# Graph aggregation, depthwise convolution and top-16 attention layer with residuals

A Trainium2 kernel in raw Bass, and a series of changes to it. Each change is traced through the code, then its result is given.

The kernel takes 128 entries two at a time: per pair it normalises, mixes tokens by the adjacency, adds a residual, normalises again, applies a three-tap convolution, and runs eight-head attention that keeps the 16 largest logits of each row. `turns` emits the same software-pipelined turn on five engines, with unrolled turns at both ends and a rolled loop of four turns between; within one turn the stages work on different pairs. The tensor engine fills five `ring` banks in the order of `CHUNKS`, and `wait_bank` makes it wait for the chunk that held the bank before; logits go to `L` and transposed probabilities to `PT`. Scalar and vector engines split the `z`, `qk`, `v`, `o` and `PT` results into high and low float16 halves, and GpSimd computes normalisation scales and some low halves. Counting semaphores order everything, and the target of a wait inside a turn is computed from the turn number by `T.count`, or by `T.dma` for the transfers.

## The inputs

The reference program's inputs, by name, type and shape:

~~~text
x: float32 [128, 128, 512]
adj: int32 [128, 128]
L0_gnn_W: float32 [512, 1024]
L0_gnn_b: float32 [512]
L0_ffn_pos_w: float32 [512, 1, 3]
L0_ffn_pos_b: float32 [512]
L0_ffn_qkv_w: float32 [1536, 512]
L0_ffn_qkv_b: float32 [1536]
L0_ffn_wo_w: float32 [512, 512]
L0_ffn_wo_b: float32 [512]
~~~

## The kernel

This version passes the check below.

~~~python
from contextlib import ExitStack
import concourse.bass as bass
from concourse import mybir
F32, F16, I32 = mybir.dt.float32, mybir.dt.float16, mybir.dt.int32
ALU = mybir.AluOpType
ACT = mybir.ActivationFunctionType
AX = mybir.AxisListType
P = 128
D = 512
CT = D // P
ITEMS = 2
PAIRS = P // ITEMS
HEADS = 8
DH = D // HEADS
PH = HEADS // 2
TOPK = 16
EPS = 1e-5
WS = 64.0
LOGIT = float(D) ** -0.5 / (WS * WS)
TAKEN = -3.0e38
RING = 5
UNROLL = 4
FIRST, LAST = 2, PAIRS - 3
LOOPS = (LAST - FIRST + 1) // UNROLL
class Turn:
    def __init__(self, i, t):
        self.i, self.t, self.rolled = i, t, not isinstance(i, int)
    def has(self, d):
        return self.rolled or 0 <= self.t + d < PAIRS
    def count(self, per, events):
        const = per * self.t + events
        if not self.rolled:
            return const
        assert const > 0
        return self.i * (per * UNROLL) + const
    def dma(self, d):
        const = 16 * ((self.t + d) // UNROLL + 1)
        if not self.rolled:
            return const
        return self.i * 16 + const
    def slot(self, d, n):
        return (self.t + d) % n
def wait(eng, sem, value):
    if not isinstance(value, int) or value > 0:
        eng.wait_ge(sem, value)
CHUNKS = ([("z", j) for j in range(4)] + [("qk", 0), ("o", 0), ("v", 0), ("v", 1)]
          + [("qk", 1), ("o", 1), ("w", 0)]
          + [("qk", 2), ("o", 2), ("w", 1)]
          + [("qk", 3), ("o", 3), ("out", 0), ("y", 0), ("y", 1), ("out", 1)])
assert len(CHUNKS) % RING == 0
def chunk_exists(T, kind, j):
    return T.has({"z": 1, "w": 1, "y": 1, "qk": 0, "v": 0, "out": -1, "o": 0 if j >= 2 else -1}[kind])
def turns(engine, emit):
    for t in range(-2, FIRST):
        emit(Turn(0, t))
    with engine.Fori(0, LOOPS) as i:
        for t in range(FIRST, FIRST + UNROLL):
            emit(Turn(i, t))
    for t in range(FIRST + UNROLL * LOOPS, PAIRS + 1):
        emit(Turn(0, t))
def build(nc, x, adj, adj_t, gnn_wt, gnn_b, pos_w, pos_b, qkv_wt, qk_b, v_b, wo_wt, wo_b, out):
    ctx = ExitStack()
    with ctx:
        def sb(name, shape, dt=F32):
            return ctx.enter_context(nc.sbuf_tensor(name, shape, dt))
        def sem(name):
            return ctx.enter_context(nc.semaphore(name))
        stage = [sb(f"stage{i}", [P, 4 * D]) for i in range(2)]
        gw = [sb(f"gw_{n}", [P, 2 * CT, D], F16) for n in ("hi", "lo")]
        qkvw = [sb(f"qkvw_{n}", [P, CT, 3 * D], F16) for n in ("hi", "lo")]
        wow = [sb(f"wow_{n}", [P, CT, D], F16) for n in ("hi", "lo")]
        adj_i = sb("adj_i", [P, P], I32)
        adjt_i = sb("adjt_i", [P, P], I32)
        adj_f = sb("adj_f", [P, P])
        deg = sb("deg", [P, 1])
        mix = sb("mix", [P, 2 * P], F16)
        ident = sb("ident", [P, P])
        eps_c = sb("eps_c", [P, ITEMS])
        half_c = sb("half_c", [P, ITEMS])
        zero_c = sb("zero_c", [P, ITEMS])
        posw = sb("posw", [P, CT, 3])
        w1p = sb("w1p", [P, CT])
        posb = sb("posb", [P, CT])
        qkb = sb("qkb", [P, 2 * CT])
        vb = sb("vb", [P, CT])
        vb_wide = sb("vb_wide", [P, CT, P])
        degb = sb("degb", [P, D])
        outb = sb("outb", [P, D])
        X = [sb(f"X{i}", [P, ITEMS, D]) for i in range(UNROLL)]
        st1 = sb("st1", [P, ITEMS, 6])
        mv1 = sb("mv1", [P, ITEMS, 2])
        ve1, rstd1, nm1, shift1 = (sb(n, [P, ITEMS]) for n in ("ve1", "rstd1", "nm1", "shift1"))
        st2 = sb("st2", [P, ITEMS, 6])
        mv2 = sb("mv2", [P, ITEMS, 2])
        ve2, rstd2, nm2, shift2 = (sb(n, [P, ITEMS]) for n in ("ve2", "rstd2", "nm2", "shift2"))
        xn = sb("xn", [P, ITEMS, D])
        xh, xl = sb("xh", [P, ITEMS, D], F16), sb("xl", [P, ITEMS, D], F16)
        zh, zl = (sb(n, [P, 4, 4 * P], F16) for n in ("zh", "zl"))
        y = sb("y", [P, ITEMS, D])
        t = sb("t", [P, CT, ITEMS, P])
        ph = [sb(f"ph{i}", [P, CT, ITEMS, P], F16) for i in range(2)]
        pl = [sb(f"pl{i}", [P, CT, ITEMS, P], F16) for i in range(2)]
        vh = [sb(f"vh{i}", [P, ITEMS, D], F16) for i in range(2)]
        vl = [sb(f"vl{i}", [P, ITEMS, D], F16) for i in range(2)]
        qh, ql = (sb(n, [P, 2, ITEMS, P], F16) for n in ("qh", "ql"))
        M = sb("M", [P, 4, P])
        m16 = sb("m16", [P, 4, TOPK])
        d16 = sb("d16", [P, 4, TOPK])
        e16 = sb("e16", [P, 4, TOPK])
        s4, ln4, b4 = (sb(n, [P, 4]) for n in ("s4", "ln4", "b4"))
        E = sb("E", [P, 4, P])
        Pm = sb("Pm", [P, 4, P])
        th, tl = (sb(n, [P, 4, P], F16) for n in ("th", "tl"))
        oh = [sb(f"oh{i}", [P, PH, ITEMS, P], F16) for i in range(2)]
        ol = [sb(f"ol{i}", [P, PH, ITEMS, P], F16) for i in range(2)]
        ring = [ctx.enter_context(nc.psum_tensor(f"ring{i}", [P, D], F32)) for i in range(RING)]
        L = [ctx.enter_context(nc.psum_tensor(f"L{i}", [P, ITEMS, P], F32)) for i in range(2)]
        PT = ctx.enter_context(nc.psum_tensor("PT", [P, 4, P], F32))
        w_load = [sem(f"w_load{i}") for i in range(2)]
        c_load = sem("c_load")
        w_hi = sem("w_hi")
        w_lo = sem("w_lo")
        p_set = sem("p_set")
        v_set = sem("v_set")
        bias_mm = sem("bias_mm")
        ready = sem("ready")
        loaded = [sem(f"loaded{i}") for i in range(UNROLL)]
        stored = [sem(f"stored{i}") for i in range(UNROLL)]
        stat1 = sem("stat1")
        scale1 = sem("scale1")
        xn_done = sem("xn_done")
        xl_done = sem("xl_done")
        xdb_done = sem("xdb_done")
        z_mm, z_hi, z_lo = sem("z_mm"), sem("z_hi"), sem("z_lo")
        w_mm, x1_done = sem("w_mm"), sem("x1_done")
        stat2 = sem("stat2")
        scale2 = sem("scale2")
        y_done = sem("y_done")
        xb_done = sem("xb_done")
        y_mm, tap1 = sem("y_mm"), sem("tap1")
        conv = sem("conv")
        p_hi, p_lo = sem("p_hi"), sem("p_lo")
        v_mm, v_hi, v_lo = sem("v_mm"), sem("v_hi"), sem("v_lo")
        qk_mm, qk_hi, qk_lo = sem("qk_mm"), sem("qk_hi"), sem("qk_lo")
        l_mm = sem("l_mm")
        top = sem("top")
        d_done, e16_done, s_done, ln_done, b_done = (sem(n) for n in
                                                     ("d_done", "e16_done", "s_done", "ln_done", "b_done"))
        e_done, p_done = sem("e_done"), sem("p_done")
        t_mm, t_hi, t_lo = sem("t_mm"), sem("t_hi"), sem("t_lo")
        o_mm, o_hi, o_lo = sem("o_mm"), sem("o_hi"), sem("o_lo")
        out_mm, out_done = sem("out_mm"), sem("out_done")
        passed = sem("passed")
        pe_passed = sem("pe_passed")
        def freed(T, kind, j):
            return {"z": lambda: (z_lo, T.count(4, 4 + j + 1)),
                    "qk": lambda: (qk_lo, T.count(4, j + 1)),
                    "o": lambda: (o_lo, T.count(4, j - 2 + 1)),
                    "v": lambda: (v_lo, T.count(2, j + 1)),
                    "w": lambda: (x1_done, T.count(2, 2 + j + 1)),
                    "out": lambda: (out_done, T.count(2, -2 + j + 1)),
                    "y": lambda: (conv, T.count(8, 8 + 4 * (j + 1)))}[kind]()
        def bank(kind, j):
            return ring[CHUNKS.index((kind, j)) % RING]
        def wait_bank(T, pe, kind, j):
            n = CHUNKS.index((kind, j)) - RING
            while True:
                B = Turn(T.i, T.t + n // len(CHUNKS))
                if B.t < -1 and not B.rolled:
                    return
                before = CHUNKS[n % len(CHUNKS)]
                if chunk_exists(B, *before):
                    wait(pe, *freed(B, *before))
                    return
                n -= RING
        blocks = [(gnn_wt[:, 0:CT, :], [w[:, 0:CT, :] for w in gw]),
                  (gnn_wt[:, CT:2 * CT, :], [w[:, CT:2 * CT, :] for w in gw])]
        blocks += [(qkv_wt[:, :, D * j:D * (j + 1)], [w[:, :, D * j:D * (j + 1)] for w in qkvw]) for j in range(3)]
        blocks += [(wo_wt[:, :, :], [w[:, :, :] for w in wow])]
        NB = len(blocks)
        def staged(n):
            return stage[n % 2][:, :].rearrange("p (a b) -> p a b", b=D)
        smalls = [(adj_i[:, :], adj), (adjt_i[:, :], adj_t), (posw[:, :, :], pos_w), (posb[:, :], pos_b),
                  (qkb[:, :], qk_b), (vb[:, :], v_b), (degb[:, :], gnn_b.to_broadcast((P, D))),
                  (outb[:, :], wo_b.to_broadcast((P, D)))]
        block = ctx.enter_context(nc.Block())
        @block.sync
        def _(sp):
            def load(T, d):
                if not T.has(d):
                    return
                if T.rolled or T.has(d - UNROLL):
                    wait(sp, stored[T.slot(d, UNROLL)], T.dma(d - UNROLL))
                sp.dma_start(X[T.slot(d, UNROLL)][:, :, :], entries(x, T, d)).then_inc(loaded[T.slot(d, UNROLL)], 16)
            def entries(array, T, d):
                a = array.rearrange("(u b) k d -> u k b d", b=ITEMS)
                return a[T.i * UNROLL + (T.t + d)]
            for dst, src in smalls:
                sp.dma_start(dst, src).then_inc(c_load, 16)
            for n, (src, _) in enumerate(blocks):
                if n >= 2:
                    sp.wait_ge(w_lo, n - 1)
                if n == NB - 1:
                    sp.wait_ge(w_lo, n)
                sp.dma_start(staged(n), src).then_inc(w_load[n % 2], 16)
            def turn(T):
                load(T, 2)
                if T.has(-1):
                    wait(sp, out_done, T.count(2, 0))
                    sp.dma_start(entries(out, T, -1), X[T.slot(-1, UNROLL)][:, :, :])\
                        .then_inc(stored[T.slot(-1, UNROLL)], 16)
            turns(sp, turn)
            for j in range(UNROLL):
                sp.wait_ge(stored[j], 16 * (PAIRS // UNROLL))
        @block.tensor
        def _(pe):
            mm = nc.tensor.matmul
            pe.wait_ge(v_set, 2)
            pe.wait_ge(w_load[(NB - 1) % 2], 16 * ((NB + 1) // 2))
            wo_f = staged(NB - 1)
            for c in range(CT):
                last = mm(ring[0][:, :], vb_wide[:, c, :], wo_f[:, c, :], start=c == 0, stop=c == CT - 1)
            last.then_inc(bias_mm, 1)
            pe.wait_ge(ready, 1)
            def three(dst, a, b, first, last):
                mm(dst, a[0], b[0], start=first, stop=False)
                mm(dst, a[0], b[1], start=False, stop=False)
                return mm(dst, a[1], b[0], start=False, stop=last)
            def mix_tokens(T, j):
                item, half = divmod(j, 2)
                if j == 0:
                    wait(pe, xl_done, T.count(1, 2))
                wait_bank(T, pe, "z", j)
                dst = bank("z", j)[:, :].rearrange("p (a b) -> p a b", a=2)
                for a in range(2):
                    c = 2 * half + a
                    mm(dst[:, a, :], xh[:, item, c * P:(c + 1) * P], mix[:, :], start=True, stop=False)
                    last = mm(dst[:, a, :], xl[:, item, c * P:(c + 1) * P], mix[:, :], start=False, stop=True)
                last.then_inc(z_mm, 1)
            def graph_weights(T, item):
                wait(pe, z_lo, T.count(4, 4 + 2 * item + 2))
                wait_bank(T, pe, "w", item)
                for n in range(2 * CT):
                    side, c = divmod(n, CT)
                    col = (c % 2) * 2 * P + side * P
                    lhs = [z[:, 2 * item + c // 2, col:col + P] for z in (zh, zl)]
                    last = three(bank("w", item)[:, :], lhs, [w[:, n, :] for w in gw], n == 0, n == 2 * CT - 1)
                last.then_inc(w_mm, 1)
            def turn_y(T, j):
                wait(pe, y_done, T.count(2, 4))
                wait_bank(T, pe, "y", j)
                dst = bank("y", j)[:, :].rearrange("p (a i k) -> p a i k", a=2, i=ITEMS)
                for a in range(2):
                    for item in range(ITEMS):
                        c = 2 * j + a
                        last = nc.tensor.transpose(dst[:, a, item, :], y[:, item, c * P:(c + 1) * P], ident[:, :])
                last.then_inc(y_mm, 1)
            def values(T, item):
                wait(pe, p_lo, T.count(2, 2))
                wait_bank(T, pe, "v", item)
                s = T.slot(0, 2)
                for c in range(CT):
                    last = three(bank("v", item)[:, :], [a[s][:, c, item, :] for a in (ph, pl)],
                                 [w[:, c, 2 * D:3 * D] for w in qkvw], c == 0, c == CT - 1)
                last.then_inc(v_mm, 1)
            def queries_keys(T, f):
                wait(pe, p_lo, T.count(2, 2))
                wait_bank(T, pe, "qk", f)
                s = T.slot(0, 2)
                for side in range(2):
                    col = side * D + f * P
                    for c in range(CT):
                        last = three(bank("qk", f)[:, side * 2 * P:(side + 1) * 2 * P],
                                     [w[:, c, col:col + P] for w in qkvw],
                                     [a[s][:, c, :, :] for a in (ph, pl)], c == 0, c == CT - 1)
                last.then_inc(qk_mm, 1)
            def logits(T, f):
                wait(pe, e_done, T.count(4, f))
                wait(pe, qk_lo, T.count(4, f + 1))
                if T.rolled:
                    pe.sem_inc(pe_passed, 1)
                for item in range(ITEMS):
                    for h in range(2):
                        r = slice(h * DH, (h + 1) * DH)
                        last = three(L[h][:, item, :], [a[r, 0, item, :] for a in (qh, ql)],
                                     [a[r, 1, item, :] for a in (qh, ql)], True, True)
                last.then_inc(l_mm, 1)
            def turn_probs(T, f):
                wait(pe, p_done, T.count(4, f))
                wait(pe, t_lo, T.count(4, f - 1))
                for j in range(4):
                    last = nc.tensor.transpose(PT[:, j, :], Pm[:, j, :], ident[:, :])
                last.then_inc(t_mm, 1)
            def weighted_values(T, f):
                s = T.slot(0 if f >= 2 else -1, 2)
                head = 2 * ((f - 2) % PH)
                wait(pe, v_lo, T.count(2, 2 if f >= 2 else 0))
                wait(pe, t_lo, T.count(4, f - 1))
                wait_bank(T, pe, "o", f)
                for item in range(ITEMS):
                    for h in range(2):
                        col = slice((head + h) * DH, (head + h + 1) * DH)
                        last = three(bank("o", f)[h * DH:(h + 1) * DH, item * P:(item + 1) * P],
                                     [v[s][:, item, col] for v in (vh, vl)],
                                     [a[:, 2 * item + h, :] for a in (th, tl)], True, True)
                last.then_inc(o_mm, 1)
            def project(T, item):
                s = T.slot(-1, 2)
                wait(pe, o_lo, T.count(4, 0))
                wait_bank(T, pe, "out", item)
                for c in range(CT):
                    last = three(bank("out", item)[:, :], [o[s][:, c, item, :] for o in (oh, ol)],
                                 [w[:, c, :] for w in wow], c == 0, c == CT - 1)
                last.then_inc(out_mm, 1)
            def turn(T):
                for f in range(PH):
                    if f == 0 and T.has(1):
                        for j in range(4):
                            mix_tokens(T, j)
                    if T.has(0):
                        queries_keys(T, f)
                    if T.has(0 if f >= 2 else -1):
                        weighted_values(T, f)
                    if f == 0 and T.has(0):
                        values(T, 0)
                    if f in (1, 2) and T.has(1):
                        graph_weights(T, f - 1)
                    if f == 3 and T.has(-1):
                        project(T, 0)
                    if T.has(0):
                        logits(T, f)
                    if T.has(0 if f >= 1 else -1):
                        turn_probs(T, f)
                    if f == 0 and T.has(0):
                        values(T, 1)
                    if f == 3 and T.has(1):
                        turn_y(T, 0)
                        turn_y(T, 1)
                    if f == 3 and T.has(-1):
                        project(T, 1)
            turns(pe, turn)
        @block.scalar
        def _(act):
            op = nc.scalar.activation
            nc.scalar.preload_act_table_set("natural_log_exp_and_others")
            for n, (_, dst) in enumerate(blocks):
                act.wait_ge(w_load[n % 2], 16 * (n // 2 + 1))
                op(dst[0], staged(n), ACT.Copy, scale=WS).then_inc(w_hi, 1)
            act.wait_ge(ready, 1)
            def normalize1(T):
                Xu = X[T.slot(2, UNROLL)]
                wait(act, scale1, T.count(4, 12))
                wait(act, xl_done, T.count(1, 2))
                for item in range(ITEMS):
                    op(xn[:, item, :], Xu[:, item, :], ACT.Identity, scale=rstd1[:, item:item + 1],
                       bias=shift1[:, item:item + 1]).then_inc(xn_done, 1)
                wait(act, z_mm, T.count(4, 8))
                wait(act, xn_done, T.count(3, 8))
                op(xh[:, :, :], xn[:, :, :], ACT.Copy).then_inc(xn_done, 1)
            def z_split(T, j):
                wait(act, z_mm, T.count(4, 4 + j + 1))
                if j == 0:
                    wait(act, w_mm, T.count(2, 2))
                op(zh[:, j, :], bank("z", j)[:, :], ACT.Copy).then_inc(z_hi, 1)
            def normalize2(T, item):
                wait(act, scale2, T.count(8, 8 + 4 * item + 4))
                if item == 0:
                    wait(act, y_mm, T.count(2, 2))
                op(y[:, item, :], X[T.slot(1, UNROLL)][:, item, :], ACT.Identity, scale=rstd2[:, item:item + 1],
                   bias=shift2[:, item:item + 1]).then_inc(y_done, 1)
            def middle_tap(T, j):
                wait(act, y_mm, T.count(2, 2 + j + 1))
                wait(act, p_lo, T.count(2, j + 1))
                src = bank("y", j)[:, :].rearrange("p (a i k) -> p a i k", a=2, i=ITEMS)
                for a in range(2):
                    c = 2 * j + a
                    last = op(t[:, c, :, :], src[:, a, :, :], ACT.Identity, scale=w1p[:, c:c + 1],
                              bias=posb[:, c:c + 1])
                last.then_inc(tap1, 1)
            def pos_split(T, j):
                wait(act, conv, T.count(8, 8 + 4 * (j + 1)))
                wait(act, qk_mm, T.count(4, 0))
                op(ph[T.slot(1, 2)][:, 2 * j:2 * j + 2, :, :], t[:, 2 * j:2 * j + 2, :, :], ACT.Copy).then_inc(p_hi, 1)
            def v_split(T, item):
                wait(act, v_mm, T.count(2, item + 1))
                wait(act, o_mm, T.count(4, -4))
                op(vh[T.slot(0, 2)][:, item, :], bank("v", item)[:, :], ACT.Copy).then_inc(v_hi, 1)
            def qk_split(T, f):
                wait(act, qk_mm, T.count(4, f + 1))
                wait(act, l_mm, T.count(4, f))
                for side in range(2):
                    n = side * CT + f
                    last = op(qh[:, side, :, :], bank("qk", f)[:, side * 2 * P:(side + 1) * 2 * P], ACT.Identity,
                              bias=qkb[:, n:n + 1])
                last.then_inc(qk_hi, 1)
            def soft_sum(T, f):
                wait(act, d_done, T.count(4, f))
                wait(act, s_done, T.count(4, f - 1))
                op(e16[:, :, :], d16[:, :, :], ACT.Exp, scale=LOGIT).then_inc(e16_done, 1)
            def soft_log(T, f):
                wait(act, s_done, T.count(4, f))
                wait(act, b_done, T.count(4, f - 1))
                op(ln4[:, :], s4[:, :], ACT.Ln).then_inc(ln_done, 1)
            def soft_exp(T, f):
                wait(act, b_done, T.count(4, f))
                wait(act, p_done, T.count(4, f - 1))
                for j in range(4):
                    item, h = divmod(j, 2)
                    last = op(E[:, j, :], L[h][:, item, :], ACT.Exp, scale=LOGIT, bias=b4[:, j:j + 1])
                last.then_inc(e_done, 1)
            def probs_split(T, f):
                wait(act, t_mm, T.count(4, f))
                wait(act, o_mm, T.count(4, f - 1))
                op(th[:, :, :], PT[:, :, :], ACT.Copy).then_inc(t_hi, 1)
            def o_split(T, f):
                s = T.slot(0 if f >= 2 else -1, 2)
                wait(act, o_mm, T.count(4, f - 1))
                if f == 2:
                    wait(act, out_mm, T.count(2, -2))
                op(oh[s][:, (f - 2) % PH, :, :], bank("o", f)[:, 0:ITEMS * P], ACT.Copy).then_inc(o_hi, 1)
            def turn(T):
                for f in range(PH):
                    softmax = T.has(0 if f >= 1 else -1)
                    if softmax:
                        soft_sum(T, f)
                    if f == 0 and T.has(1):
                        for j in range(4):
                            z_split(T, j)
                    if T.has(0):
                        qk_split(T, f)
                    if softmax:
                        soft_log(T, f)
                    if T.has(0 if f >= 2 else -1):
                        o_split(T, f)
                    if softmax:
                        soft_exp(T, f)
                    if f == 0 and T.has(0):
                        v_split(T, 0)
                    if softmax:
                        probs_split(T, f)
                    if f == 0 and T.has(0):
                        v_split(T, 1)
                    if f in (1, 2) and T.has(1):
                        normalize2(T, f - 1)
                    if f == 3 and T.has(1):
                        for j in range(2):
                            middle_tap(T, j)
                    if f == 3 and T.has(2):
                        normalize1(T)
                    if f == 3 and T.has(1):
                        for j in range(2):
                            pos_split(T, j)
            turns(act, turn)
        @block.vector
        def _(dve):
            stt, tt = nc.vector.scalar_tensor_tensor, nc.vector.tensor_tensor
            dve.wait_ge(c_load, 16 * len(smalls))
            dve.wait_ge(p_set, 3)
            nc.vector.memset(vb_wide[:, :, :], 1.0).then_inc(v_set, 1)
            dve.wait_ge(v_set, 1)
            tt(vb_wide[:, :, :], vb_wide[:, :, :], vb[:, :].rearrange("p (c o) -> p c o", o=1).to_broadcast((P, CT, P)),
               ALU.mult).then_inc(v_set, 1)
            nc.vector.tensor_copy(adj_f[:, :], adj_i[:, :]).then_inc(v_set, 1)
            nc.vector.tensor_copy(mix[:, P:2 * P], adjt_i[:, :])
            nc.vector.tensor_scalar(w1p[:, :], posw[:, :, 1], 1.0, None, ALU.add)
            nc.vector.tensor_scalar(qkb[:, :], qkb[:, :], WS, None, ALU.mult)
            dve.wait_ge(v_set, 3)
            nc.vector.tensor_reduce(deg[:, :], adj_f[:, :], AX.X, ALU.add).then_inc(v_set, 1)
            dve.wait_ge(v_set, 4)
            nc.vector.tensor_scalar(mix[:, 0:P], ident[:, :], deg[:, 0:1], None, ALU.mult)
            nc.vector.tensor_scalar(degb[:, :], degb[:, :], deg[:, 0:1], None, ALU.mult)
            for n, (_, dst) in enumerate(blocks):
                if n == NB - 1:
                    dve.wait_ge(bias_mm, 1)
                    tt(outb[:, :], ring[0][:, :], outb[:, :], ALU.add)
                dve.wait_ge(w_hi, n + 1)
                stt(out=dst[1], in0=staged(n), scalar=WS, in1=dst[0], op0=ALU.mult, op1=ALU.subtract).then_inc(w_lo, 1)
            dve.wait_ge(w_lo, NB)
            nc.vector.memset(st1[:, :, :], 0.0).then_inc(ready, 1)
            dve.wait_ge(ready, 1)
            def apart(sem, value):
                if not isinstance(value, int) or value > 0:
                    dve.wait_ge(sem, value)
                    dve.sem_inc(passed, 1)
            def stats1(T):
                Xu = X[T.slot(2, UNROLL)]
                wait(dve, scale1, T.count(4, 8))
                apart(loaded[T.slot(2, UNROLL)], T.dma(2))
                for item in range(ITEMS):
                    nc.vector.bn_stats(st1[:, item, :], Xu[:, item, :]).then_inc(stat1, 1)
                for item in range(ITEMS):
                    apart(stat1, T.count(4, 8 + item + 1))
                    nc.vector.bn_aggr(mv1[:, item, :], st1[:, item, :]).then_inc(stat1, 1)
            def z_split(T, j):
                wait(dve, z_hi, T.count(4, 4 + j + 1))
                tt(zl[:, j, :], bank("z", j)[:, :], zh[:, j, :], ALU.subtract).then_inc(z_lo, 1)
            def residual(T, item):
                Xu = X[T.slot(1, UNROLL)]
                wait(dve, xdb_done, T.count(1, 2))
                wait(dve, w_mm, T.count(2, 2 + item + 1))
                stt(out=Xu[:, item, :], in0=bank("w", item)[:, :], scalar=1 / WS, in1=Xu[:, item, :], op0=ALU.mult,
                    op1=ALU.add).then_inc(x1_done, 1)
                wait(dve, scale2, T.count(8, 4 * item + 4))
                apart(x1_done, T.count(2, 2 + item + 1))
                nc.vector.bn_stats(st2[:, item, :], Xu[:, item, :]).then_inc(stat2, 1)
                apart(stat2, T.count(4, 4 + 2 * item + 1))
                nc.vector.bn_aggr(mv2[:, item, :], st2[:, item, :]).then_inc(stat2, 1)
            def outer_taps(T, j):
                src = bank("y", j)[:, :].rearrange("p (a i k) -> p a i k", a=2, i=ITEMS)
                wait(dve, tap1, T.count(2, 2 + j + 1))
                for a in range(2):
                    c = 2 * j + a
                    stt(out=t[:, c, :, 1:P], in0=src[:, a, :, 0:P - 1], scalar=posw[:, c, 0:1], in1=t[:, c, :, 1:P],
                        op0=ALU.mult, op1=ALU.add).then_inc(conv, 1)
                for a in range(2):
                    c = 2 * j + a
                    wait(dve, conv, T.count(8, 8 + 4 * j + a + 1))
                    stt(out=t[:, c, :, 0:P - 1], in0=src[:, a, :, 1:P], scalar=posw[:, c, 2:3],
                        in1=t[:, c, :, 0:P - 1], op0=ALU.mult, op1=ALU.add).then_inc(conv, 1)
            def v_split(T, item):
                s = T.slot(0, 2)
                wait(dve, v_hi, T.count(2, item + 1))
                tt(vl[s][:, item, :], bank("v", item)[:, :], vh[s][:, item, :], ALU.subtract).then_inc(v_lo, 1)
            def qk_split(T, f):
                wait(dve, qk_hi, T.count(4, f + 1))
                for side in range(2):
                    n = side * CT + f
                    last = stt(out=ql[:, side, :, :], in0=bank("qk", f)[:, side * 2 * P:(side + 1) * 2 * P],
                               scalar=qkb[:, n:n + 1], in1=qh[:, side, :, :], op0=ALU.add, op1=ALU.subtract)
                last.then_inc(qk_lo, 1)
            def select(T, f):
                n = 16 * (f - 1)
                def of(j):
                    item, h = divmod(j, 2)
                    return L[h][:, item, :]
                wait(dve, ln_done, T.count(4, f - 1))
                apart(l_mm, T.count(4, f))
                for j in range(4):
                    nc.vector.max(m16[:, j, 0:8], of(j)).then_inc(top, 1)
                for j in range(4):
                    if j in (0, 3):
                        apart(top, T.count(64, n + (3 if j == 0 else 4)))
                    nc.vector.match_replace(M[:, j, :], m16[:, j, 0:8], of(j), TAKEN).then_inc(top, 1)
                for j in range(4):
                    if j in (0, 3):
                        apart(top, T.count(64, n + 4 + (3 if j == 0 else 4)))
                    nc.vector.max(m16[:, j, 8:16], M[:, j, :]).then_inc(top, 1)
                for j in range(4):
                    if j in (0, 3):
                        apart(top, T.count(64, n + 8 + (3 if j == 0 else 4)))
                    nc.vector.match_replace(M[:, j, :], m16[:, j, 8:16], M[:, j, :], TAKEN).then_inc(top, 1)
                wait(dve, e16_done, T.count(4, f - 1))
                tt(d16[:, :, :], m16[:, :, :], m16[:, :, 0:1].to_broadcast((P, 4, TOPK)), ALU.subtract)\
                    .then_inc(d_done, 1)
            def soft_sum(T, f):
                wait(dve, e16_done, T.count(4, f))
                nc.vector.tensor_reduce(s4[:, :], e16[:, :, :], AX.X, ALU.add).then_inc(s_done, 1)
            def soft_bias(T, f):
                wait(dve, ln_done, T.count(4, f))
                wait(dve, e_done, T.count(4, f - 1))
                stt(out=b4[:, :], in0=m16[:, :, 0], scalar=-LOGIT, in1=ln4[:, :], op0=ALU.mult, op1=ALU.subtract)\
                    .then_inc(b_done, 1)
            def keep(T, f):
                wait(dve, e_done, T.count(4, f))
                wait(dve, t_mm, T.count(4, f - 1))
                stt(out=Pm[:, :, :], in0=M[:, :, :], scalar=TAKEN, in1=E[:, :, :], op0=ALU.is_equal, op1=ALU.mult)\
                    .then_inc(p_done, 1)
            def probs_split(T, f):
                wait(dve, t_hi, T.count(4, f))
                tt(tl[:, :, :], PT[:, :, :], th[:, :, :], ALU.subtract).then_inc(t_lo, 1)
            def o_split(T, f):
                s = T.slot(0 if f >= 2 else -1, 2)
                wait(dve, o_hi, T.count(4, f - 1))
                tt(ol[s][:, (f - 2) % PH, :, :], bank("o", f)[:, 0:ITEMS * P].rearrange("p (i k) -> p i k", i=ITEMS),
                   oh[s][:, (f - 2) % PH, :, :], ALU.subtract).then_inc(o_lo, 1)
            def finish(T, item):
                Xu = X[T.slot(-1, UNROLL)]
                wait(dve, xb_done, T.count(2, -2 + item + 1))
                wait(dve, out_mm, T.count(2, -2 + item + 1))
                stt(out=Xu[:, item, :], in0=bank("out", item)[:, :], scalar=1 / (WS * WS), in1=Xu[:, item, :],
                    op0=ALU.mult, op1=ALU.add).then_inc(out_done, 1)
            def turn(T):
                for f in range(PH):
                    softmax = T.has(0 if f >= 1 else -1)
                    if softmax:
                        select(T, f)
                    if f == 0 and T.has(1):
                        for j in range(4):
                            z_split(T, j)
                    if T.has(0):
                        qk_split(T, f)
                    if softmax:
                        soft_sum(T, f)
                    if T.has(0 if f >= 2 else -1):
                        o_split(T, f)
                    if softmax:
                        soft_bias(T, f)
                    if f == 3 and T.has(2):
                        stats1(T)
                    if f == 0 and T.has(0):
                        v_split(T, 0)
                    if softmax:
                        keep(T, f)
                    if f in (1, 2) and T.has(1):
                        residual(T, f - 1)
                    if f == 3 and T.has(-1):
                        finish(T, 0)
                    if softmax:
                        probs_split(T, f)
                    if f == 0 and T.has(0):
                        v_split(T, 1)
                    if f == 3 and T.has(1):
                        outer_taps(T, 0)
                        outer_taps(T, 1)
                    if f == 3 and T.has(-1):
                        finish(T, 1)
            turns(dve, turn)
        @block.gpsimd
        def _(pool):
            tt = nc.gpsimd.tensor_tensor
            nc.gpsimd.memset(ident[:, :], 0.0).then_inc(p_set, 1)
            nc.gpsimd.memset(eps_c[:, :], EPS)
            nc.gpsimd.memset(zero_c[:, :], 0.0)
            nc.gpsimd.memset(half_c[:, :], -0.5).then_inc(p_set, 1)
            pool.wait_ge(p_set, 2)
            nc.gpsimd.affine_select(out=ident[:, :], in_=ident[:, :], compare_op=ALU.not_equal, fill=1.0, base=0,
                                    pattern=[[-1, P]], channel_multiplier=1).then_inc(p_set, 1)
            pool.wait_ge(ready, 1)
            def scales(T, mv, ve, rstd, nm, shift, sem, per, at):
                tt(ve, mv[1], eps_c[:, 0:ve.shape[1]], ALU.add).then_inc(sem, 1)
                wait(pool, sem, T.count(per, at + 1))
                tt(rstd, ve, half_c[:, 0:ve.shape[1]], ALU.pow).then_inc(sem, 1)
                wait(pool, sem, T.count(per, at + 2))
                tt(nm, mv[0], rstd, ALU.mult).then_inc(sem, 1)
                wait(pool, sem, T.count(per, at + 3))
                tt(shift, zero_c[:, 0:ve.shape[1]], nm, ALU.subtract).then_inc(sem, 1)
            def normalize1(T):
                wait(pool, stat1, T.count(4, 12))
                wait(pool, xn_done, T.count(3, 6))
                scales(T, (mv1[:, :, 0], mv1[:, :, 1]), ve1[:, :], rstd1[:, :], nm1[:, :], shift1[:, :], scale1, 4, 8)
                wait(pool, xn_done, T.count(3, 9))
                wait(pool, z_mm, T.count(4, 8))
                tt(xl[:, :, :], xn[:, :, :], xh[:, :, :], ALU.subtract).then_inc(xl_done, 1)
                Xu = X[T.slot(2, UNROLL)]
                for item in range(ITEMS):
                    last = tt(Xu[:, item, :], Xu[:, item, :], degb[:, :], ALU.add)
                last.then_inc(xdb_done, 1)
            def normalize2(T, item):
                r = slice(item, item + 1)
                wait(pool, stat2, T.count(4, 4 + 2 * item + 2))
                wait(pool, y_done, T.count(2, item + 1))
                scales(T, (mv2[:, r, 0], mv2[:, r, 1]), ve2[:, r], rstd2[:, r], nm2[:, r], shift2[:, r], scale2, 8,
                       8 + 4 * item)
                wait(pool, y_done, T.count(2, 2 + item + 1))
                Xu = X[T.slot(1, UNROLL)]
                tt(Xu[:, item, :], Xu[:, item, :], outb[:, :], ALU.add).then_inc(xb_done, 1)
            def pos_split(T, j):
                c = slice(2 * j, 2 * j + 2)
                s = T.slot(1, 2)
                wait(pool, p_hi, T.count(2, 2 + j + 1))
                tt(pl[s][:, c, :, :], t[:, c, :, :], ph[s][:, c, :, :], ALU.subtract).then_inc(p_lo, 1)
            def turn(T):
                if T.has(1):
                    for item in range(ITEMS):
                        normalize2(T, item)
                if T.has(2):
                    normalize1(T)
                if T.has(1):
                    for j in range(2):
                        pos_split(T, j)
            turns(pool, turn)
_OUT = ("out_0_dram", (P, P, D))
def kernel(x, adj, L0_gnn_W, L0_gnn_b, L0_ffn_pos_w, L0_ffn_pos_b, L0_ffn_qkv_w, L0_ffn_qkv_b, L0_ffn_wo_w,
           L0_ffn_wo_b):
    import numpy as np
    import concourse.bacc as bacc
    from concourse.bass_utils import run_bass_kernel_spmd
    def columns(w):
        w = np.asarray(w)
        return w.T.reshape(w.shape[1] // P, P, w.shape[0]).transpose(1, 0, 2)
    def by_channel(v):
        v = np.asarray(v)
        return v.reshape((v.shape[0] // P, P) + v.shape[1:]).swapaxes(0, 1)
    qkv_b = np.asarray(L0_ffn_qkv_b)
    inputs = {
        "x": x, "adj": adj, "adj_t": np.asarray(adj).T, "gnn_wt": columns(L0_gnn_W),
        "gnn_b": np.asarray(L0_gnn_b).reshape(1, D), "pos_w": by_channel(np.asarray(L0_ffn_pos_w).reshape(D, 3)),
        "pos_b": by_channel(L0_ffn_pos_b), "qkv_wt": columns(L0_ffn_qkv_w), "qk_b": by_channel(qkv_b[:2 * D]),
        "v_b": by_channel(qkv_b[2 * D:]), "wo_wt": columns(L0_ffn_wo_w), "wo_b": np.asarray(L0_ffn_wo_b).reshape(1, D),
    }
    nc = bacc.Bacc("TRN2", target_bir_lowering=False, num_devices=1)
    arrays, args = {}, []
    for name, a in inputs.items():
        a = np.ascontiguousarray(a)
        arrays[f"in_{name}_dram"] = a
        args.append(nc.dram_tensor(f"in_{name}_dram", a.shape, mybir.dt.from_np(a.dtype), kind="ExternalInput").ap())
    args.append(nc.dram_tensor(_OUT[0], _OUT[1], F32, kind="ExternalOutput").ap())
    build(nc, *args)
    return run_bass_kernel_spmd(nc, [arrays], core_ids=[0]).results[0][_OUT[0]]
~~~

## The check

Each version is built for the chip and then run in the instruction-level simulator with its race detector on. The run must end, and the outputs must be finite and agree with the reference within bounds. A version can fail by a data race (a PSUM bank conflict among them), a semaphore race, a deadlock, NaN or inf, wrong values, a read of memory that it has not written, or a refusal by the build. The simulator fills memory that was never written with NaN and refuses most reads of bytes that still belong to an earlier tile.

## Change 1, to the kernel above

~~~diff
--- before.py
+++ after.py
@@ -114,7 +114,7 @@
         oh = [sb(f"oh{i}", [P, PH, ITEMS, P], F16) for i in range(2)]
         ol = [sb(f"ol{i}", [P, PH, ITEMS, P], F16) for i in range(2)]
         ring = [ctx.enter_context(nc.psum_tensor(f"ring{i}", [P, D], F32)) for i in range(RING)]
-        L = [ctx.enter_context(nc.psum_tensor(f"L{i}", [P, ITEMS, P], F32)) for i in range(2)]
+        L = [ctx.enter_context(nc.psum_tensor(f"L{i}", [P, 2, ITEMS, P], F32)) for i in range(2)]
         PT = ctx.enter_context(nc.psum_tensor("PT", [P, 4, P], F32))
         w_load = [sem(f"w_load{i}") for i in range(2)]
         c_load = sem("c_load")
@@ -282,7 +282,7 @@
                 for item in range(ITEMS):
                     for h in range(2):
                         r = slice(h * DH, (h + 1) * DH)
-                        last = three(L[h][:, item, :], [a[r, 0, item, :] for a in (qh, ql)],
+                        last = three(L[h][:, f % 2, item, :], [a[r, 0, item, :] for a in (qh, ql)],
                                      [a[r, 1, item, :] for a in (qh, ql)], True, True)
                 last.then_inc(l_mm, 1)
             def turn_probs(T, f):
@@ -406,7 +406,7 @@
                 wait(act, p_done, T.count(4, f - 1))
                 for j in range(4):
                     item, h = divmod(j, 2)
-                    last = op(E[:, j, :], L[h][:, item, :], ACT.Exp, scale=LOGIT, bias=b4[:, j:j + 1])
+                    last = op(E[:, j, :], L[h][:, (f - 1) % 2, item, :], ACT.Exp, scale=LOGIT, bias=b4[:, j:j + 1])
                 last.then_inc(e_done, 1)
             def probs_split(T, f):
                 wait(act, t_mm, T.count(4, f))
@@ -532,7 +532,7 @@
                 n = 16 * (f - 1)
                 def of(j):
                     item, h = divmod(j, 2)
-                    return L[h][:, item, :]
+                    return L[h][:, (f - 1) % 2, item, :]
                 wait(dve, ln_done, T.count(4, f - 1))
                 apart(l_mm, T.count(4, f))
                 for j in range(4):
~~~

The change gives each `L` tensor a second slot per partition, has `logits` write slot `f % 2`, and has `soft_exp` and `select` read slot `(f - 1) % 2`. Two things are to be checked: whether the enlarged `L` tensors fit in PSUM beside `ring` and `PT`, and whether each reader's slot is the one `logits` wrote for that step, across the turn boundary as well.

Each `L` tensor now takes 2 * 2 * 128 * 4 = 2048 bytes per partition. A `ring` tensor takes 512 * 4 = 2048 bytes and `PT` takes 4 * 128 * 4 = 2048. The Trainium skill's page "PSUM — Partial Sum Buffer" gives a partition eight banks of 2 KiB. Five, two and one tensors make eight, so everything fits.

`logits(T, f)` brings `l_mm` to 4t + f + 1, and `select(T, f)` waits for 4t + f, so it consumes step f - 1. For `f` 1, 2 and 3, `(f - 1) % 2` is 0, 1, 0, the slots of steps 0, 1 and 2. At `f == 0`, `-1 % 2` is 1 in Python, and the step consumed is step 3 of the turn before, written to `3 % 2`, also 1.

`logits` still waits for `e_done` at 4t + f, which `soft_exp(T, f)` raises after reading step f - 1. That `soft_exp` follows `b_done`, which depends through `d_done` on `select`'s wait for `top` at `n + 12`, past its eight reads of `L`. No reader overlaps a write.

Verdict: it passes the check.

Result: the version passed the check.

## Change 2, to the kernel above

~~~diff
--- before.py
+++ after.py
@@ -43,10 +43,10 @@
 def wait(eng, sem, value):
     if not isinstance(value, int) or value > 0:
         eng.wait_ge(sem, value)
-CHUNKS = ([("z", j) for j in range(4)] + [("qk", 0), ("o", 0), ("v", 0), ("v", 1)]
-          + [("qk", 1), ("o", 1), ("w", 0)]
-          + [("qk", 2), ("o", 2), ("w", 1)]
-          + [("qk", 3), ("o", 3), ("out", 0), ("y", 0), ("y", 1), ("out", 1)])
+CHUNKS = ([("z", j) for j in range(4)] + [("qk", 0), ("v", 0), ("v", 1), ("o", 0)]
+          + [("qk", 1), ("w", 0), ("o", 1)]
+          + [("qk", 2), ("w", 1), ("o", 2)]
+          + [("qk", 3), ("out", 0), ("y", 0), ("y", 1), ("out", 1), ("o", 3)])
 assert len(CHUNKS) % RING == 0
 def chunk_exists(T, kind, j):
     return T.has({"z": 1, "w": 1, "y": 1, "qk": 0, "v": 0, "out": -1, "o": 0 if j >= 2 else -1}[kind])
@@ -95,6 +95,8 @@
         ve2, rstd2, nm2, shift2 = (sb(n, [P, ITEMS]) for n in ("ve2", "rstd2", "nm2", "shift2"))
         xn = sb("xn", [P, ITEMS, D])
         xh, xl = sb("xh", [P, ITEMS, D], F16), sb("xl", [P, ITEMS, D], F16)
+        zf = sb("zf", [P, 4, 4 * P])
+        vf = sb("vf", [P, ITEMS, D])
         zh, zl = (sb(n, [P, 4, 4 * P], F16) for n in ("zh", "zl"))
         y = sb("y", [P, ITEMS, D])
         t = sb("t", [P, CT, ITEMS, P])
@@ -153,10 +155,10 @@
         passed = sem("passed")
         pe_passed = sem("pe_passed")
         def freed(T, kind, j):
-            return {"z": lambda: (z_lo, T.count(4, 4 + j + 1)),
+            return {"z": lambda: (z_hi, T.count(4, 4 + j + 1)),
                     "qk": lambda: (qk_lo, T.count(4, j + 1)),
                     "o": lambda: (o_lo, T.count(4, j - 2 + 1)),
-                    "v": lambda: (v_lo, T.count(2, j + 1)),
+                    "v": lambda: (v_hi, T.count(2, j + 1)),
                     "w": lambda: (x1_done, T.count(2, 2 + j + 1)),
                     "out": lambda: (out_done, T.count(2, -2 + j + 1)),
                     "y": lambda: (conv, T.count(8, 8 + 4 * (j + 1)))}[kind]()
~~~

The change reorders `CHUNKS`, adds the buffers `zf` and `vf`, and makes `freed` report `z` and `v` banks by `z_hi` and `v_hi` in place of `z_lo` and `v_lo`. Two things are to be checked: whether the new `CHUNKS` order agrees with the order in which the tensor engine fills the banks, and whether every read of a `z` or `v` bank precedes its reported release.

The tensor engine's `turn` still fills `("o", 0)` before `("v", 0)`, `("o", 1)` before `("w", 0)`, `("o", 2)` before `("w", 1)`, and `("o", 3)` before `("out", 0)`, so the new list disagrees with it. `wait_bank` looks five entries back: from `("o", 0)` to `("z", 2)`, from `("o", 1)` to `("v", 0)`, from `("o", 2)` to `("qk", 1)`, from `("o", 3)` to `("qk", 3)`. Those are filled earlier in the program too, so the disagreement alone makes no chunk wait on a later one.

The scalar `z_split` copies a bank into `zh` and raises `z_hi`. The vector `z_split` waits for that same `z_hi` and then reads `bank("z", j)` again to form `zl`. At t = 0, `("v", 0)` has index 5 and bank 0, last held by `("z", 0)`, so `values(T, 0)` waits for `z_hi` at 5. The vector subtract of chunk 0 waits for 5 as well. `p_lo` at 2 concerns earlier work. One increment frees the matmul write and the vector read of `ring[0]` together.

The Trainium skill's page "PSUM — Partial Sum Buffer" calls that a bank collision. `v_hi` likewise no longer covers the vector read of the `v` banks, which are handed on later.

Verdict: it fails with a data race.

Result: the version failed with a data race.

~~~text
PsumBankConflict: PSUM bank conflict (core 0): PE WRITE(ring0) and the earlier DVE READ(ring0) both use PSUM bank 0, partitions 0-31, and nothing orders them: the earlier instruction is DVE instruction #44 and engine PE is only synchronized with DVE instructions through #43. Two engines may not access one 2048-byte PSUM bank within the same 32-partition quadrant at the same time, reads included and whether or not their bytes overlap (here partitions 0-127 on DVE and 0-127 on PE): the bank is one single-ported RAM per partition and the hardware does not arbitrate. On trn2 the NEFF runs to completion and NRT reports TRAINIUM_NC_ERROR_TYPE_PSUM_COLLISION (NRT_EXEC_COMPLETED_WITH_ERR, code 1004), a colliding read can return corrupted data and a colliding Activation or DVE write is mostly dropped; measured for every pairing of a PE write, an Activation read or write and a DVE read or write in one block, clean across quadrants and across banks. Order the two with a semaphore wait, or put them on different banks. (neuron-cc's scheduler fences such pairs, in a pass concourse does not run; Tile serializes the accesses to each PSUM bank.)
[cut]
~~~

## Change 3, to the kernel above

~~~diff
--- before.py
+++ after.py
@@ -421,17 +421,20 @@
             def turn(T):
                 for f in range(PH):
                     softmax = T.has(0 if f >= 1 else -1)
+                    if f == 3 and T.has(1):
+                        normalize2(T, 1)
+                    if f == 0 and T.has(1):
+                        z_split(T, 0)
+                        z_split(T, 1)
                     if softmax:
                         soft_sum(T, f)
                     if f == 0 and T.has(1):
-                        for j in range(4):
-                            z_split(T, j)
+                        z_split(T, 2)
+                        z_split(T, 3)
                     if T.has(0):
                         qk_split(T, f)
                     if softmax:
                         soft_log(T, f)
-                    if T.has(0 if f >= 2 else -1):
-                        o_split(T, f)
                     if softmax:
                         soft_exp(T, f)
                     if f == 0 and T.has(0):
~~~

The change, in the scalar engine's `turn`, calls `z_split` for chunks 0 and 1 before `soft_sum`, adds a `normalize2(T, 1)` call at `f == 3`, and removes the `o_split` call. Two things are to be checked: whether `y_done` advances per turn by the number its waiters count on, and whether `o_hi` receives the increments that the vector engine's `o_split` waits for.

The line `normalize2(T, f - 1)` for `f in (1, 2)` stays, so `normalize2(T, 1)` now runs at `f == 2` and again at `f == 3`. `y_done` rises by 3 per turn, while `turn_y` and GpSimd's `normalize2` count on 2. At t = -1 both calls wait for `scale2` at 8 * (-1) + 16 = 8, and the `y_mm` wait applies only to `item == 0`. The first is the last call at `f == 2` and the second is the first call at `f == 3`, so the two follow each other on the scalar queue, and both write `y[:, 1, :]`.

Issue in order is not completion, and the second call waits on nothing that the first raises. Its write to `y` is unordered against the earlier one. GpSimd may also add `outb` to the `X` row it reads, once `y_done` reaches 2, so the second result can differ on a chip.

The only increment of `o_hi` is in the scalar `o_split`, which is no longer called. The vector engine's `o_split` at t = 0, `f == 2` waits for `o_hi` at 1, which never comes. That stall lies a turn later, so the write to `y` is met first.

Verdict: it fails with a data race.

Result: the version failed with a data race.

~~~text
RaceCondition: Single-core race (core 0)
WRITE(y) without proper synchronization with prior op WRITE(y) which is Activation instruction #15, but this WRITE is only synchronized with Activation instructions through #14.
Prior Instruction I-3411 : ACT Activation wait:S[scale2]>=8 out=[dt.float32@y_set+512:[[1024, 128], [1, 512]]] in=[dt.float32@X0_set+512:[[1024, 128], [1, 512]], dt.float32@shift2_set+1:[[2, 128], [1, 1]], dt.float32@rstd2_set+1:[[2, 128], [1, 1]], 0] func=ActivationFunctionType.Identity  update:S[y_done]++1
Current Instruction I-3413 : ACT Activation wait:S[scale2]>=8 out=[dt.float32@y_set+512:[[1024, 128], [1, 512]]] in=[dt.float32@X0_set+512:[[1024, 128], [1, 512]], dt.float32@shift2_set+1:[[2, 128], [1, 1]], dt.float32@rstd2_set+1:[[2, 128], [1, 1]], 0] func=ActivationFunctionType.Identity  update:S[y_done]++1
~~~
